# A change to a kernel

A Trainium2 kernel in Tile for eight cores. Each change is traced through the code before it is run; then its result is given, and at the end why.

## The inputs

From the reference program:

~~~python
kernel_name = 'mk_conv_preact_d2_conv_nchw384_ee4bc8'
~~~

The reference program's inputs, by name, type and shape, before any split over the cores:

~~~text
x: bfloat16 [16, 384, 32, 32]
L0_conv_qkv_w: bfloat16 [1152, 384]
L0_conv_proj_w: bfloat16 [384, 384]
L0_conv_proj_b: bfloat16 [384]
L1_conv_Wf: bfloat16 [384, 384]
L1_conv_bf: bfloat16 [384]
L1_conv_Wv: bfloat16 [384, 384]
L1_conv_bv: bfloat16 [384]
L1_conv_Wp: bfloat16 [384, 384]
L1_conv_bp: bfloat16 [384]
L1_conv_sim_alpha: bfloat16 [1]
L1_conv_sim_beta: bfloat16 [1]
~~~

## The kernel

This version passes the check below. Parts that the changes do not touch are left out, as marked.

~~~python
import concourse.bass as bass
import concourse.tile as tile
from concourse import mybir
from concourse.libnrt import (
    PhysicalAddress,
    get_dma_mask_from_physical,
    logical_to_physical_core_id,
)
BF = mybir.dt.bfloat16
F32 = mybir.dt.float32
AF = mybir.ActivationFunctionType
AL = mybir.AluOpType
AX = mybir.AxisListType
ET = mybir.EngineType
CORES = 8
P = 128
C = 384
KT = 3
N = 1024
HN = 512
HD0 = 32
SCALE = HD0 ** -0.5
EPS_GN = 1e-5
EPS2 = 1e-24
ALL = [list(range(CORES))]
def input_shard_spec():
    return {"x": (("core_a", "core_b"), None, None, None)}
def _phys(arm, rank):
    return logical_to_physical_core_id(
        arm.logical - arm.logical % CORES + rank, arm.node_id_4, trn_type="TRN2"
    )
def _bc(ap, axis, n):
    a = ap.unsqueeze(axis)
    shape = list(a.shape)
    shape[axis] = n
    return a.to_broadcast(shape)
class K:
    pass
def kernel(tc, ins, outs):
    nc = tc.nc
    out = outs[0]
    from contextlib import ExitStack
    with ExitStack() as keep, ExitStack() as es:
        _body(tc, nc, ins, out, keep, es)
class Step:
    def __init__(self, fn, pe=0, dve=0, need=0, gap=0, due=None, cols=None):
        self.cols = int(pe * 1.9) if cols is None else cols
        self.fn, self.pe, self.dve, self.need, self.gap, self.due = fn, pe, dve, need, gap, due
class Banks:
    def __init__(self, pool):
        self.pool, self.ids, self.pos = pool, [7], 0
    def use(self, ids):
        self.ids, self.pos = list(ids), 0
    def swap(self, old):
        b = self.ids[self.pos % len(self.ids)]
        rest = [self.ids[(self.pos + 1 + i) % len(self.ids)] for i in range(len(self.ids) - 1)]
        self.use(rest + ([] if old is None else [old]))
        return b
    def _next(self, dtype):
        b = self.ids[self.pos % len(self.ids)]
        self.pos += 1
        w = HN if dtype == F32 else 2 * HN
        return self.pool.tile([P, w], dtype, name=f"b{b}_{w}", offset=b * 2048)
    def full(self, dtype=F32):
        return self._next(dtype)
    def small(self, dtype=F32):
        return self._next(dtype)
class SafeBanks(Banks):
    def __init__(self, pool):
        self.pool = pool
    def _next(self, dtype):
        w = HN if dtype == F32 else 2 * HN
        return self.pool.tile([P, w], dtype, name=f"safe_{w}")
def _body(tc, nc, ins, out, keep, es):
    pool = lambda name, bufs: es.enter_context(tc.sbuf_pool(name=name, bufs=bufs))
    cp = keep.enter_context(tc.sbuf_pool(name="const", bufs=1))
    pp = pool("probs", 4)
    x3 = pool("x3", 3)
    d2 = pool("d2", 2)
    l1 = pool("l1s", 1)
    sp = pool("small", 3)
    psum = es.enter_context(tc.psum_pool(name="ps", bufs=1))
    bk = Banks(psum)
    x = ins["x"]
    hb = nc.sync.partition_id() % 2
    xf = x.rearrange("b (k p) h w -> b p k (h w)", p=P)
    V, A, G, T = nc.vector, nc.scalar, nc.gpsimd, nc.tensor
    g = G
    rounds = []
    for idx, kind in enumerate(("whole", "half", "half")):
        r = K()
        r.idx, r.half, r.safe = idx, kind == "half", False
        r.nch = 1 if r.half else 2
        rounds.append(r)
    last = rounds[-1]
    def load_x(r):
        r.x = x3.tile([P, KT, N], BF, name="x")
        for k in range(KT):
            if r.safe:
                nc.sync.dma_start(
                    r.x[:, k, :],
                    xf[bass.ds(hb * 2 + r.idx, 1), :, k, :].rearrange("b p n -> p (b n)"),
                )
            elif r.half:
                s = 1 + r.idx
                nc.sync.dma_start(r.x[:, k, 0:HN], xf[s, :, k, bass.ds(hb * HN, HN)])
                nc.sync.dma_start(
                    r.x[:, k, HN:N], xf[s, :, k, bass.ds(HN - hb * HN, HN)]
                )
            else:
                nc.sync.dma_start(
                    r.x[:, k, :], xf[bass.ds(hb, 1), :, k, :].rearrange("b p n -> p (b n)")
                )
    load_x(rounds[0])
    wq3 = [d2.tile([P, KT, HN], BF, name="xn1"), d2.tile([P, KT, HN], BF, name="xn1"),
           d2.tile([P, KT, HN], BF, name="f2")]
    wsrc = ins["L0_conv_qkv_w"].rearrange("(t p) c -> p t c", p=P)
    for t in (0, 3, 6, 7, 8, 1, 4, 2, 5):
        nc.sync.dma_start(wq3[t // 3][:, t % 3, 0:C], wsrc[:, t, :])
    names = ("L0_conv_proj_w", "L1_conv_Wf", "L1_conv_Wv", "L1_conv_Wp")
    wn = {}
    for nm, tag in zip(names, ("f", "f", "y", "y")):
        wn[nm] = d2.tile([P, KT, HN], BF, name=tag)
        nc.sync.dma_start(wn[nm][:, :, 0:C], ins[nm].rearrange("(t p) c -> p t c", p=P))
    def vec(nm, eng):
        b = cp.tile([P, KT], BF, name="b_" + nm)
        with nc.allow_non_contiguous_dma(reason="bias vectors"):
            nc.sync.dma_start(b[:], ins[nm].rearrange("(k p) -> p k", p=P))
        f = cp.tile([P, KT], F32, name="f_" + nm)
        eng.tensor_copy(f[:], b[:])
        return f
    ident = cp.tile([P, P], BF, name="ident")
    V.memset(ident[:], 1.0)
# ... lines 134 to 137 left out
    def band(t, pattern, base, mult, width, value):
        V.memset(t, value)
        g.affine_select(
            out=t, in_=t, compare_op=AL.is_ge, fill=0.0, base=base,
            pattern=pattern, channel_multiplier=mult,
        )
        g.affine_select(
            out=t, in_=t, compare_op=AL.is_ge, fill=0.0, base=width - 1 - base,
            pattern=[[-s, n] for s, n in pattern], channel_multiplier=-mult,
        )
    neghalf = cp.tile([P, 32], F32, name="neghalf")
    V.memset(neghalf[:], -0.5)
    ind = cp.tile([P, KT, 32], F32, name="ind")
    band(ind[:], [[P, KT], [-12, 32]], 0, 1, 12, 1.0 / 12.0)
    indT = cp.tile([32, C], F32, name="indT")
    band(indT[:], [[1, C]], 0, -12, 12, 1.0)
    wqkvT = cp.tile([P, KT, 9 * P], BF, name="wqkvT")
    wT = {nm: cp.tile([P, KT, C], BF, name="T_" + nm) for nm in wn}
    pjT, wfT, wvT, wpT = (wT[n] for n in names)
    def tr_w(jobs, act=False):
        ps = bk.full(BF)
        for b, (src, _) in enumerate(jobs):
            for k in range(KT):
                T.transpose(
                    ps[:, b * HN + k * P : b * HN + (k + 1) * P], src[:, k * P : (k + 1) * P], ident[:]
                )
        for b, (_, dst) in enumerate(jobs):
            (A.copy if act else V.tensor_copy)(
                dst, ps[:, b * HN : b * HN + C].rearrange("p (k c) -> p k c", k=KT)
            )
    def tr_qkv(ts, act):
        tr_w([(wq3[t // 3][:, t % 3, 0:C], wqkvT[:, :, t * P : (t + 1) * P]) for t in ts], act)
    def group_aggr(st, nchunk):
        mv = sp.tile([P, KT, 2], F32, name="mv")
        for k in range(KT):
            V.bn_aggr(mv[:, k, :], st[:, k, 0:nchunk, :].rearrange("p n s -> p (n s)"))
        sq = sp.tile([P, KT], F32, name="sq")
        V.tensor_tensor(sq[:], mv[:, :, 0], mv[:, :, 0], op=AL.mult)
        V.tensor_tensor(mv[:, :, 1], mv[:, :, 1], sq[:], op=AL.add)
        return mv
    def group_stats(mv):
        ps = bk.small()
        for k in range(KT):
            T.matmul(
                ps[0:32, 0:2], lhsT=ind[:, k, :], rhs=mv[:, k, :], start=k == 0, stop=k == KT - 1
            )
        gs = sp.tile([32, 2], F32, name="gs")
        V.tensor_copy(gs[:], ps[0:32, 0:2])
        return gs
    def group_rstd(gs, on_pool=True):
        sq = sp.tile([32, 1], F32, name="gsq")
        V.tensor_tensor(sq[:], gs[:, 0:1], gs[:, 0:1], op=AL.mult)
        gr = sp.tile([32, 2], F32, name="gr")
        V.tensor_copy(gr[:, 0:1], gs[:, 0:1])
        va = sp.tile([32, 1], F32, name="va")
        V.scalar_tensor_tensor(va[:], gs[:, 1:2], EPS_GN, sq[:], op0=AL.add, op1=AL.subtract)
        if on_pool:
            g.tensor_tensor(gr[:, 1:2], va[:], neghalf[0:32, 0:1], op=AL.pow)
            return gr
        I32 = mybir.dt.int32
        y = sp.tile([32, 1], F32, name="gy")
        a = sp.tile([32, 1], F32, name="ga")
        V.tensor_scalar(a[:].bitcast(I32), va[:].bitcast(I32), 1, None, op0=AL.logical_shift_right)
        V.tensor_scalar(
            y[:].bitcast(I32), a[:].bitcast(I32), -1.0, float(0x5F3759DF), op0=AL.mult, op1=AL.add
        )
        for it in range(3):
# ... lines 205 to 208 left out
            )
        return gr
    def group_coeffs(gr):
        ps = bk.small()
        for k in range(KT):
            T.matmul(
                ps[:, 2 * k : 2 * k + 2], lhsT=indT[:, k * P : (k + 1) * P], rhs=gr[:],
                start=True, stop=True,
            )
        co = sp.tile([P, KT, 2], F32, name="co")
        V.tensor_copy(co[:], ps[:, 0 : 2 * KT].rearrange("p (k s) -> p k s", k=KT))
        return co
    def bn1(r, k, h):
        if k + h == 0:
            r.st = sp.tile([P, KT, 2, 6], F32, name="st")
        if True:
            V.bn_stats(r.st[:, k, h, :], r.x[:, k, h * HN : (h + 1) * HN])
    def gn1m(r):
        r.mv = group_aggr(r.st, 2)
    def gn1a(r):
        r.gs = group_stats(r.mv)
    def gn1b(r):
        r.gr = group_rstd(r.gs)
    def gn1c(r):
        r.co = group_coeffs(r.gr)
    def xn1(r, k, eng):
        if k == 0:
            r.xn = d2.tile([P, KT, N], BF, name="xn")
        eng.tensor_scalar(
            r.xn[:, k, :], r.x[:, k, :], r.co[:, k, 0:1], r.co[:, k, 1:2],
            op0=AL.subtract, op1=AL.mult,
        )
    def alloc_qkv(r):
        h = "h" if r.half else ""
        pl = d2 if r.half else l1
        r.q = pl.tile([P, KT, r.nch * HN], BF, name="q" + h)
        r.k = x3.tile([P, KT, N], BF, name="k")
        r.v = x3.tile([P, 8, 12, 33], BF, name="v")
        g.memset(r.v[:, :, :, 32:33], 1.0)
        r.on = [None] * r.nch
        r.o = [None] * r.nch
    def qk_proj(r, dst, wt, t, ch, act=False):
        ps = bk.full()
        for k in range(KT):
            T.matmul(
                ps[:], lhsT=wqkvT[:, k, wt * P : (wt + 1) * P],
                rhs=r.xn[:, k, ch * HN : (ch + 1) * HN], start=k == 0, stop=k == KT - 1,
            )
        (A.copy if act else V.tensor_copy)(dst()[:, t, ch * HN : (ch + 1) * HN], ps[:])
    def v_proj(r, mt):
        ps = bk.full()
        for k in range(KT):
            T.matmul(
                ps[:, 0:C], lhsT=r.xn[:, k, mt * P : (mt + 1) * P],
                rhs=wqkvT[:, k, 6 * P : 9 * P], start=k == 0, stop=k == KT - 1,
            )
        V.tensor_copy(r.v[:, mt, :, 0:32], ps[:, 0:C].rearrange("p (h d) -> p h d", h=12))
    FULL = lambda fn, gap=0, due=None: Step(fn, 790, 690, 1, gap, due)
    def qstep(r, t, c):
        return FULL(lambda: qk_proj(r, lambda: r.q, t, t, c), 0, r.first + 24 * t + 96 * c)
    def kstep(r, t, c):
        return FULL(
            lambda: qk_proj(r, lambda: r.k, 3 + t, t, c), 0, r.first + 24 * t + 12 * c
        )
    def vstep(r, m):
        return Step(lambda: v_proj(r, m), 600, 560, 1, 0, r.first + 3 * m + (12 if r.idx == 0 else 4))
    def prep_chain(r):
        c = [Step(lambda: load_x(r), 0, 0, 0, 0)]
        c += [Step(lambda k=k, h=h: bn1(r, k, h), 0, 700, 0, 6 if k + h == 0 else 0) for k in range(KT) for h in range(2)]
        c += [
            Step(lambda: gn1m(r), 0, 600, 0, 0), Step(lambda: gn1a(r), 80, 150, 1, 2),
            Step(lambda: gn1b(r), 0, 250, 0, 0), Step(lambda: gn1c(r), 80, 100, 1, 3),
        ]
        c += [Step(lambda k=k: xn1(r, k, V), 0, 450, 0, 0) for k in range(KT)]
        c += [Step(lambda: alloc_qkv(r))]
        q0 = qstep(r, 0, 0)
        q0.gap = 2
        c += [q0, kstep(r, 0, 0), kstep(r, 0, 1)]
        c += [vstep(r, m) for m in range(8)]
        for t in (1, 2):
            c += [qstep(r, t, 0), kstep(r, t, 0), kstep(r, t, 1)]
        return c
    rcall = cp.tile([P, 16, 12], F32, name="rcall")
    ogrp = K()
    ogrp.n, ogrp.id = 0, None
    def pv(r, ch, gi, m, i, pt, pi):
        if m == 0 and i == 0:
            b = bk.swap(ogrp.id)
            ogrp.id = b
            ogrp.bank = psum.tile([P, HN], F32, name=f"o_ps{b}", offset=b * 2048)
            ogrp.t = ogrp.bank[:, 0:396].rearrange("p (n h d) -> p n h d", n=4, h=3)
        for nt in range(4):
            T.matmul(
                ogrp.t[:, nt, i, :], lhsT=pt[:, pi, nt * P : (nt + 1) * P],
                rhs=r.v[:, m, 3 * gi + i, :], start=m == 0 and i == 0 and nt == 0,
                stop=m == 7, skip_group_check=True,
            )
        if m == 7 and i == 2:
            if gi == 0:
                r.on[ch] = x3.tile([P, 4, C], BF, name="on")
            rc = rcall[:, ogrp.n, :].rearrange("p (n h) -> p n h", n=4)
            ogrp.n += 1
            V.reciprocal(rc, ogrp.t[:, :, :, 32])
            V.tensor_tensor(
                r.on[ch][:, :, gi * 96 : (gi + 1) * 96].rearrange("p n (h d) -> p n h d", h=3),
                ogrp.t[:, :, :, 0:32], _bc(rc, 3, 32), op=AL.mult,
            )
    def warm(n):
        for _ in range(n):
            T.matmul(
                ogrp.bank[:, 396:512], lhsT=ident[:], rhs=wqkvT[:, 0, 0:116], start=False,
                stop=True, skip_group_check=True,
            )
    def o_tr(r, ch, cts, act=False):
        if 0 in cts:
            r.o[ch] = d2.tile([P, KT, HN], BF, name="o")
        ps = bk.full(BF)
        for b, ct in enumerate(cts):
            for nt in range(4):
# ... lines 328 to 330 left out
                )
        n = len(cts)
        (A.copy if act else V.tensor_copy)(
            r.o[ch][:, cts[0] : cts[0] + n, :].rearrange("p c n -> p (c n)"), ps[:, 0 : n * HN]
        )
    def proj_res(r, ch, ot):
        if ot == 0:
            if ch == 0:
                r.x1 = [None] * r.nch
                r.st2 = sp.tile([P, KT, 2, 6], F32, name="st")
            r.x1[ch] = (d2 if ch == 0 else l1).tile([P, KT, HN], BF, name=f"x1_{ch}")
# ... lines 342 to 351 left out
    def bn2(r, ch, ot):
        V.bn_stats(r.st2[:, ot, ch, :], r.x1[ch][:, ot, :])
    def gn2m(r):
        r.mv2 = group_aggr(r.st2, r.nch)
    def gn2a(r):
        r.gs2 = group_stats(r.mv2)
        if r.half:
            gs = r.gs2
            r.peer = sp.tile([32, 2], F32, name="peer")
            with tc.collective(
                replica_groups=ALL, shared_outs=[r.peer[:]], sems=1, alternate_barrier_sems=True
            ) as cc:
                (recv,) = cc.sems
# ... lines 365 to 375 left out
    def gn2b(r):
        gs = r.gs2
        if r.half:
            av = sp.tile([32, 2], F32, name="av")
            V.tensor_tensor(av[:], gs[:], r.peer[:], op=AL.add)
            gs = sp.tile([32, 2], F32, name="gs")
            V.tensor_scalar(gs[:], av[:], 0.5, None, op0=AL.mult)
        r.gr2 = group_rstd(gs, on_pool=r is last)
    def gn2c(r):
        r.co2 = group_coeffs(r.gr2)
    def l1_chain(r, ch, fast=False):
        s = K()
        S = []
        x1 = lambda: r.x1[ch]
        def norm2(k):
            if k == 0:
                s.xn = d2.tile([P, KT, HN], BF, name="xn1")
            V.tensor_scalar(
                s.xn[:, k, :].rearrange("p (f w h) -> p w f h", f=2, w=16),
                x1()[:, k, :].rearrange("p (w f h) -> p w f h", f=2, w=16),
                r.co2[:, k, 0:1], r.co2[:, k, 1:2], op0=AL.subtract, op1=AL.mult,
            )
        def pooled(k):
            if k == 0:
                s.xs = d2.tile([P, KT, 32], F32, name="xs")
                s.xp = d2.tile([P, KT, 32], BF, name="xp")
            v = x1()[:, k, :].rearrange("p (a w f h b) -> p f a h w b", a=4, w=4, f=2, b=4)
            for f in range(2):
                V.tensor_reduce(
                    s.xs[:, k, f * 16 : (f + 1) * 16].rearrange("p (a h) -> p a h", a=4),
                    v[:, f], axis=AX.XY, op=AL.add,
                )
        def pooled2():
            V.tensor_scalar(s.xs[:], s.xs[:], 1.0 / 16.0, None, op0=AL.mult)
            for k in range(KT):
                V.tensor_scalar(
                    s.xs[:, k, :], s.xs[:, k, :], r.co2[:, k, 0:1], r.co2[:, k, 1:2],
                    op0=AL.subtract, op1=AL.mult,
                )
            V.tensor_copy(s.xp[:], s.xs[:])
        def fproj(dt):
            if dt == 0:
                s.f = d2.tile([P, KT, HN], BF, name="f")
                s.f2 = d2.tile([P, KT, HN], BF, name="f2")
# ... lines 420 to 428 left out
            else:
                V.tensor_scalar(s.f[:, dt, :], ps[:], bf_[:, dt : dt + 1], None, op0=AL.add)
                g.tensor_tensor(s.f2[:, dt, :], s.f[:, dt, :], s.f[:, dt, :], op=AL.mult)
        def xtr(g2):
            if g2 == 0:
                s.xT = d2.tile([P, 4, C], BF, name="xT")
            ps = bk.full(BF)
            for b in range(2):
                gi = 2 * g2 + b
                for k in range(KT):
                    T.transpose(
                        ps[:, b * HN + k * P : b * HN + (k + 1) * P],
                        s.xn[:, k, gi * P : (gi + 1) * P], ident[:],
                    )
            (A.copy if fast else V.tensor_copy)(
# ... lines 444 to 446 left out
        def centers():
# ... lines 448 to 454 left out
            s.cen = d2.tile([P, KT, 32], F32, name="cen")
# ... lines 456 to 459 left out
            s.c2 = d2.tile([P, KT, 32], F32, name="c2")
            V.tensor_tensor(s.c2[:], s.cen[:], s.cen[:], op=AL.mult)
        def norms():
            ps = bk.small()
            for k in range(KT):
                T.matmul(
                    ps[0:8, 32:64], lhsT=hm32[:, k, :], rhs=s.c2[:, k, :], start=k == 0, stop=k == KT - 1
                )
            for gi in range(4):
                for k in range(KT):
                    T.matmul(
                        ps[:, gi * 8 : gi * 8 + 8], lhsT=s.f2[:, k, gi * P : (gi + 1) * P],
                        rhs=hmb[:, k, :], start=k == 0, stop=k == KT - 1,
                    )
            s.nq = sp.tile([P, 64], F32, name="nq")
            V.memset(s.nq[:, 32:64], 1.0)
            V.tensor_scalar(s.nq[0:8, 32:64], ps[0:8, 32:64], EPS2, None, op0=AL.max)
            V.tensor_scalar(s.nq[:, 0:32], ps[:, 0:32], EPS2, None, op0=AL.max)
        def newton(it):
            I32 = mybir.dt.int32
            if it == 0:
                s.ny = sp.tile([P, 64], F32, name="ny")
                s.na = sp.tile([P, 64], F32, name="na")
                V.tensor_scalar(
                    s.na[:].bitcast(I32), s.nq[:].bitcast(I32), 1, None, op0=AL.logical_shift_right
                )
                V.tensor_scalar(
# ... lines 487 to 495 left out
        def centers2():
            ps = bk.small()
            for k in range(KT):
                T.matmul(
                    ps[:, k * 32 : k * 32 + 32], lhsT=hmT[:, k * P : (k + 1) * P], rhs=s.rcn,
                    start=True, stop=True,
                )
            cen = d2.tile([P, KT, 2, 16], F32, name="cenn")
# ... lines 504 to 507 left out
            s.cbd = d2.tile([P, KT, 2, 8, 16], BF, name="cbd")
# ... lines 509 to 514 left out
        def sims():
            ps = bk.full()
            for gi in range(4):
                for k in range(KT):
                    T.matmul(
                        ps[:, gi * P : (gi + 1) * P], lhsT=s.f[:, k, gi * P : (gi + 1) * P],
                        rhs=s.cbd[:, k, gi // 2].rearrange("p h m -> p (h m)"),
                        start=k == 0, stop=k == KT - 1,
                    )
            s.sg = d2.tile([P, HN], F32, name="sg")
            V.tensor_tensor(v3(s.sg), v3(ps), _bc(s.rt, 2, 16), op=AL.mult)
        def tanh():
            A.activation(s.sg[:], s.sg[:], AF.Tanh, bias=abh[:, 1:2], scale=abh[:, 0:1])
        def arg1():
            V.tensor_scalar(s.sg[:], s.sg[:], 0.5, 0.5, op0=AL.mult, op1=AL.add)
            s.mx = sp.tile([P, 32], F32, name="mx")
            V.tensor_reduce(s.mx[:], v3(s.sg), axis=AX.X, op=AL.max)
        def arg2():
            s.eq = d2.tile([P, HN], BF, name="eq")
            V.tensor_tensor(v3(s.eq), v3(s.sg), _bc(s.mx[:], 2, 16), op=AL.is_equal)
            s.wr = d2.tile([P, HN], BF, name="wr")
            V.tensor_tensor(v3(s.wr), v3(s.eq), _bc(ramp[:], 1, 32), op=AL.mult)
        def arg3():
            s.wm = sp.tile([P, 32], F32, name="wm")
            V.tensor_reduce(s.wm[:], v3(s.wr), axis=AX.X, op=AL.max)
        def arg4():
            V.tensor_tensor(v3(s.eq), v3(s.wr), _bc(s.wm[:], 2, 16), op=AL.is_equal)
            s.w = d2.tile([P, 4, P], BF, name="w")
            V.tensor_tensor(
                s.w[:].rearrange("p g (h m) -> p (g h) m", m=16), v3(s.eq), _bc(s.mx[:], 2, 16),
                op=AL.mult,
            )
        def wtrans():
            ps = bk.small(BF)
            for gi in range(4):
                T.transpose(ps[:, gi * P : (gi + 1) * P], s.w[:, gi, :], ident[:])
            s.wt = d2.tile([P, HN], BF, name="wt")
            (A.copy if fast else V.tensor_copy)(s.wt[:], ps[:, 0:HN])
        def xagg(cts):
            if 0 in cts:
                s.xa = d2.tile([P, KT, 2 * P], BF, name="xa")
# ... lines 556 to 578 left out
            if len(cts) == 1:
                s1 = sp.tile([P, 2], F32, name="s1")
                V.tensor_scalar(s1[:], ps[:, 256:258], 1.0, None, op0=AL.add)
                s.ri = sp.tile([P, 2], F32, name="ri")
                V.reciprocal(s.ri[:], s1[:])
        def agg(dts):
            if 0 in dts:
                s.abd = d2.tile([P, KT, 2 * P], BF, name="abd")
# ... lines 587 to 599 left out
        def gmat(f):
# ... lines 601 to 608 left out
            s.gs[f] = d2.tile([P, C], BF, name="gs_")
# ... lines 610 to 612 left out
        def outp(ot):
            if ot == 0:
                s.y = d2.tile([P, KT, HN], BF, name="y")
# ... lines 616 to 627 left out
        def sims_f(f):
            if f == 0:
                s.sg = d2.tile([P, HN], F32, name="sg")
                s.eq = d2.tile([P, HN], BF, name="eq")
                s.wr = d2.tile([P, HN], BF, name="wr")
                s.w = d2.tile([P, 4, P], BF, name="w")
                s.wt = d2.tile([P, HN], BF, name="wt")
                s.mx = sp.tile([P, 32], F32, name="mx")
                s.wm = sp.tile([P, 32], F32, name="wm")
                s.xa = d2.tile([P, KT, 2 * P], BF, name="xa")
                s.abd = d2.tile([P, KT, 2 * P], BF, name="abd")
                s.ri = sp.tile([P, 2], F32, name="ri")
# ... lines 640 to 669 left out
        def agg_f(f):
# ... lines 671 to 704 left out
            s1 = sp.tile([P, 1], F32, name="s1f")
# ... lines 706 to 708 left out
        def outp_f(ot):
            if ot == 0:
                s.y = d2.tile([P, KT, HN], BF, name="y")
# ... lines 712 to 747 left out
        S += [Step(lambda: xtr(0), 400, 550, 1, cols=0), Step(lambda: newton(2), 0, 700, 0, 1)]
        S += [Step(lambda: xtr(1), 400, 550, 1, cols=0), Step(lambda: newton(3), 0, 700, 0, 1)]
        S += [Step(centers2, 80, 1000, 1, 1), Step(sims, 800, 600, 1, 2)]
        S += [Step(tanh, 0, 0, 0, 2), Step(arg1, 0, 1200, 0, 2), Step(arg2, 0, 1200, 0, 0)]
        S += [Step(arg3, 0, 600, 0, 0), Step(arg4, 0, 1200, 0, 1)]
        S += [Step(wtrans, 270, 350, 1, 1, cols=0)]
        S += [
            Step(lambda q=q: xagg(q), 280 * len(q), 450 * len(q), 1, cols=512 * len(q))
            for q in ((0, 1), (2,))
        ]
        S += [
            Step(lambda q=q: agg(q), 400 * len(q), 430 * len(q), 1, 1 if 0 in q else 0)
            for q in ((0, 1), (2,))
        ]
        S += [Step(lambda q=q: gmat(q), 600, 550, 1, 1 if q == 0 else 0) for q in range(2)]
        S += [Step(lambda o=o: outp(o), 270, 800, 1, 1 if o == 0 else 0) for o in range(KT)]
        S += [Step(lambda: (send_all if r.safe else send)(r, ch, s))]
        return S
    def send(r, ch, s):
        pieces = [(k, k + 1) for k in range(KT)] if r is last else [(0, KT)]
        lands = [
            nc.dram_tensor(f"land_{r.idx}_{ch}_{a}", [CORES, P, (b - a) * HN], BF) for a, b in pieces
        ]
        of = out.rearrange("b (k p) h w -> b p k (h w)", p=P)
        def dst(rank, a, b):
            pair, half = rank // 2, rank % 2
            if r.half:
                n, c = 4 * pair + 1 + r.idx, half
            else:
                n, c = 4 * pair + half, ch
            return of[n, :, a:b, c * HN : (c + 1) * HN]
        def dst2(par, k):
            n, c = (1 + r.idx, par) if r.half else (par, ch)
            return of[n::4, :, k, c * HN : (c + 1) * HN].rearrange("b p n -> p b n")
        for a, b in pieces:
            nc.sync.dma_start(dst(0, a, b), s.y[:, a:b, :])
        with tc.collective(
            replica_groups=ALL, shared_outs=[t[:, :, :] for t in lands], sems=len(pieces),
            alternate_barrier_sems=True,
        ) as cc:
            for arm in tc.SwitchCoreId([ET.Pool, ET.SP]):
# ... lines 789 to 798 left out
                else:
# ... lines 800 to 804 left out
                    for (a, b), land, recv in zip(pieces, lands, cc.sems):
                        cc.wait_inc(recv, n, acquire=[land[:, :, :]])
                        for k in range(a, b):
                            lk = land[:, :, (k - a) * HN : (k - a + 1) * HN]
                            for par in range(2):
                                q = lk.rearrange("(r two) p n -> two p r n", two=2)[par]
                                d = dst2(par, k)
                                nc.sync.dma_start(
                                    d if par else d[:, 1:, :], q if par else q[:, 1:, :]
                                )
    def send_all(r, ch, s):
        every = gp.tile([P, CORES, KT * HN], BF, name="every")
        with tc.collective(
            replica_groups=ALL, shared_outs=[every[:]], sems=1, alternate_barrier_sems=True
        ) as cc:
            (recv,) = cc.sems
# ... lines 821 to 827 left out
        for k in range(KT):
            nc.sync.dma_start(
                of[r.idx :: 2, :, k, ch * HN : (ch + 1) * HN].rearrange("b p n -> p b n"),
                ev[:, :, k, :],
            )
    def guard_local():
        lo = cp.tile([P, 192], BF, name="lo")
        rc = rcall[:].rearrange("p a b -> p (a b)")
        V.tensor_scalar(lo[:], rc, 1e-30, None, op0=AL.is_ge)
        V.scalar_tensor_tensor(lo[:], rc, 1e20, lo[:], op0=AL.is_le, op1=AL.mult)
        okp = sp.tile([P, 1], F32, name="okp")
        V.tensor_reduce(okp[:], lo[:], axis=AX.X, op=AL.min)
        late_consts.okp = okp
    def guard_exchange():
        ps = bk.small()
        okb = sp.tile([P, 1], BF, name="okb")
        V.tensor_copy(okb[:], late_consts.okp[:])
        T.matmul(ps[0:1, 0:1], lhsT=okb[:], rhs=ones1[:], start=True, stop=True)
        mine = cp.tile([1, 1], F32, name="mine")
        V.tensor_copy(mine[:], ps[0:1, 0:1])
        every = cp.tile([1, CORES, 1], F32, name="evok")
        with tc.collective(
            replica_groups=ALL, shared_outs=[every[:]], sems=1, alternate_barrier_sems=True
        ) as cc:
            (recv,) = cc.sems
# ... lines 853 to 856 left out
        tot = sp.tile([1, 1], F32, name="tot")
        V.tensor_reduce(tot[:], every[:].rearrange("p r f -> p (r f)"), axis=AX.X, op=AL.add)
        bad = cp.tile([1, 1], mybir.dt.int32, name="bad")
        V.tensor_scalar(bad[:], tot[:], -1.0, float(CORES * P), op0=AL.mult, op1=AL.add)
        late_consts.bad = bad
    def safe_attn(r, ch):
        r.on[ch] = x3.tile([P, 4, C], BF, name="on")
        for nt in range(4):
            n0 = ch * HN + nt * P
            for hd in range(12):
                j, t = 32 * (hd % 4), hd // 4
                sps = psum.tile([P, N], F32, name="ssafe")
                for mh in range(2):
                    T.matmul(
                        sps[:, mh * HN : (mh + 1) * HN], lhsT=r.q[j : j + 32, t, n0 : n0 + P],
                        rhs=r.k[j : j + 32, t, mh * HN : (mh + 1) * HN], start=True, stop=True,
                    )
                mx = sp.tile([P, 1], F32, name="smx")
                V.tensor_reduce(mx[:], sps[:], axis=AX.X, op=AL.max)
                nm = sp.tile([P, 1], F32, name="snm")
                V.tensor_scalar(nm[:], mx[:], -SCALE, None, op0=AL.mult)
                pr = pp.tile([P, N], BF, name="psafe")
                A.activation(pr[:], sps[:], AF.Exp, bias=nm[:], scale=SCALE)
                tp = psum.tile([P, N], BF, name="tsafe")
                for m in range(8):
                    T.transpose(tp[:, m * P : (m + 1) * P], pr[:, m * P : (m + 1) * P], ident[:])
                pt = pp.tile([P, N], BF, name="ptsafe")
                A.copy(pt[:], tp[:])
                ops = psum.tile([P, HN], F32, name="osafe")
                for m in range(8):
                    T.matmul(
                        ops[:, 0:33], lhsT=pt[:, m * P : (m + 1) * P], rhs=r.v[:, m, hd, :],
                        start=m == 0, stop=m == 7,
                    )
                rc = sp.tile([P, 1], F32, name="src")
                V.reciprocal(rc[:], ops[:, 32:33])
                V.tensor_scalar(
                    r.on[ch][:, nt, hd * 32 : (hd + 1) * 32], ops[:, 0:32], rc[:], None, op0=AL.mult
                )
    def safe_round(idx):
        r = K()
        r.idx, r.half, r.safe, r.nch, r.first = idx, False, True, 2, 0
        load_x(r)
        for k in range(KT):
# ... lines 901 to 909 left out
        for t in range(KT):
            for c in range(2):
                qk_proj(r, lambda: r.q, t, t, c)
                qk_proj(r, lambda: r.k, 3 + t, t, c)
        for m in range(8):
            v_proj(r, m)
        for ch in range(2):
# ... lines 917 to 926 left out
        for ch in range(2):
            for st in l1_chain(r, ch):
                st.fn()
    r0 = rounds[0]
    from contextlib import ExitStack
    man = ExitStack()
# ... lines 933 to 936 left out
    for k in range(KT):
        for h in range(2):
            bn1(r0, k, h)
    alloc_qkv(r0)
    for ts in ((0, 3), (6, 7), (8, 1), (4,)):
        tr_qkv(ts, True)
    gn1m(r0)
    gn1a(r0)
    gn1b(r0)
    gn1c(r0)
    for k in range(KT):
        xn1(r0, k, V)
    qk_proj(r0, lambda: r0.q, 0, 0, 0, act=True)
    qk_proj(r0, lambda: r0.k, 3, 0, 0)
    late_consts = K()
    hm32 = cp.tile([P, KT, 8], F32, name="hm32")
    hmb = cp.tile([P, KT, 8], BF, name="hmb")
    hmT = cp.tile([8, C], F32, name="hmT")
    ones1 = cp.tile([P, 1], BF, name="ones1")
    ramp = cp.tile([P, 16], BF, name="ramp")
    bvg = cp.tile([P, C], F32, name="bvg")
    abh = cp.tile([P, 2], F32, name="abh")
    ab = cp.tile([P, 2], BF, name="ab")
    with nc.allow_non_contiguous_dma(reason="scalars"):
        nc.sync.dma_start(ab[:, 0:1], ins["L1_conv_sim_alpha"][:].partition_broadcast(P))
        nc.sync.dma_start(ab[:, 1:2], ins["L1_conv_sim_beta"][:].partition_broadcast(P))
    band(hm32[:], [[P, KT], [-48, 8]], 0, 1, 48, 1.0)
    g.tensor_copy(hmb[:], hm32[:])
# ... lines 965 to 973 left out
    def mk_bvg():
        bvbd = d2.tile([P, KT, 8, 16], BF, name="abd")
        for k in range(KT):
            V.tensor_scalar(
                bvbd[:, k], _bc(hmb[:, k, :], 2, 16), bv_[:, k : k + 1], None, op0=AL.mult
            )
        ps = bk.full()
        for k in range(KT):
            T.matmul(
                ps[:, 0:C], lhsT=bvbd[:, k].rearrange("p h m -> p (h m)"), rhs=wpT[:, k, :],
                start=k == 0, stop=k == KT - 1,
            )
        V.tensor_copy(bvg[:], ps[:, 0:C])
    units = []
    for r in rounds:
        r.first = len(units)
        for ch in range(r.nch):
            for gi in range(4):
                for m in range(8):
                    for i in range(3):
                        units.append((r, ch, gi, m, i))
    slots, i = [], 0
    while i < len(units):
        w = 3 if len(slots) % 2 == 0 else 2
        slots.append((i, units[i : i + w]))
        i += w
    chains = []
    class Chain:
        def __init__(self, steps, start, then=None):
            self.steps, self.at, self.then = list(steps), start, then
            if self.steps:
                self.at += self.steps[0].gap
        def take(self, slot):
            st = self.steps.pop(0)
            st.chain = self
            if self.steps:
                self.at = slot + self.steps[0].gap
            return st
    s0 = [kstep(r0, 0, 1)] + [vstep(r0, m) for m in range(8)]
    s0 += [kstep(r0, 1, 0), qstep(r0, 1, 0), kstep(r0, 1, 1)]
    s0 += [Step(lambda: tr_qkv((2, 5), False), 400, 650, 1, cols=0)]
    s0 += [kstep(r0, 2, 0), qstep(r0, 2, 0), kstep(r0, 2, 1)]
    s0 += [qstep(r0, t, 1) for t in range(KT)]
    chains.append(Chain(s0, 0))
    prep = prep_chain(rounds[1])
    c1 = Chain(prep, 1)
    chains.append(c1)
    chains.append(
        Chain(
            [
                Step(
                    lambda js=js: tr_w(
                        [(wn[nm][:, t, 0:C], wT[nm][:, :, t * P : (t + 1) * P]) for nm, t in js]
                    ),
                    400, 650, 1, cols=0,
                )
                for js in zip(*[iter([(nm, t) for nm in names for t in range(KT)])] * 2)
            ]
            + [Step(mk_bvg, 600, 900, 1, 1)],
            12,
        )
    )
    prep = prep_chain(rounds[2])
    for st in prep:
        st.gap += 1 if st.need else 0
    c2 = Chain(prep, 45)
    chains.append(c2)
    def post_steps(r, ch):
        p = [
            Step(lambda c=c: o_tr(r, ch, c), 270 * len(c), 350 * len(c), 1, cols=0)
            for c in ((0, 1), (2,))
        ]
        for ot in range(KT):
            p.append(FULL(lambda ot=ot: proj_res(r, ch, ot), 1 if ot == 0 else 0))
            p.append(Step(lambda ot=ot: bn2(r, ch, ot), 0, 650))
        if ch == r.nch - 1:
            p += [
                Step(lambda: gn2m(r), 0, 600, 0, 0), Step(lambda: gn2a(r), 80, 150, 1, 2),
                Step(lambda: gn2b(r), 0, 400, 0, 3 if r.half else 0),
                Step(lambda: gn2c(r), 80, 100, 1, 3),
            ]
        return p
    pvq = []
    prev_cols = 0
    debt, hold = [0], [-1]
    BUDGET, WARM = (420, 680), 900
    spent_pe = spent_dve = 0.0
    bk.use([5, 7, 6])
    def start_l1(rr):
        for c in range(rr.nch):
            chains.append(Chain(l1_chain(rr, c), cur[0] + 1 + 2 * c))
    def pvs(si):
        n = 0
        while pvq and pvq[0][0] <= si and n < 6:
            a = pvq.pop(0)[1]
            pv(*a)
            n += 1
            rr, ch, gi, m, i = a[:5]
            if m == 7 and i == 2:
                debt[0] += 800
                hold[0] = si
                if gi == 3 and rr is not last:
                    fin = (lambda rr=rr: start_l1(rr)) if ch == rr.nch - 1 else None
                    chains.insert(0, Chain(post_steps(rr, ch), si + 1, then=fin))
                if gi == 2 and rr is last:
                    chains.insert(0, Chain([Step(lambda: o_tr(rr, 0, (0, 1)), 540, 700, 1, cols=0)], si + 2))
    cur = [0]
    for si, (u0, us) in enumerate(slots):
        cur[0] = si
        for c in chains:
            while any(st.due is not None and st.due < u0 + len(us) for st in c.steps):
                c.take(si).fn()
        early = si < 6
        wid = 3 if si % 2 == 0 else 2
        s_ps = psum.tile([P, wid, HN], F32, name=f"s{wid}", offset=(si % 2) * 6144)
        for p, (r, ch, gi, m, i) in enumerate(us):
            hd = 3 * gi + i
            j = hd % 4
            T.matmul(
                s_ps[:, p, :], lhsT=r.k[32 * j : 32 * j + 32, hd // 4, m * P : (m + 1) * P],
                rhs=r.q[32 * j : 32 * j + 32, hd // 4, ch * HN : (ch + 1) * HN], start=True, stop=True,
            )
        pt = pp.tile([P, wid, HN], BF, name=f"p{wid}")
        A.activation(pt[:, 0 : len(us)], s_ps[:, 0 : len(us)], AF.Exp, scale=SCALE)
        lag = 6 if si < 6 else 2
        for p, u in enumerate(us):
            pvq.append((si + lag, (*u, pt, p)))
        cols = used = 0
        spent_pe = max(spent_pe - BUDGET[wid - 2], -900)
        spent_dve = max(spent_dve - (1250 if wid == 3 else 850) + debt[0], -1500)
        debt[0] = 0
        picks = []
        for c in list(chains):
            while (
                c.steps and c.at <= si
                and used + c.steps[0].need <= (1 if hold[0] == si - 1 else 2)
                and (c.steps[0].pe == 0 or spent_pe < (2000 if early else 300))
                and (c.steps[0].dve == 0 or spent_dve < (2000 if early else 600))
            ):
                st = c.take(si)
                picks.append(st)
                used += st.need
                cols += st.cols
                spent_pe += st.pe
                spent_dve += st.dve
        pvs(si)
        for st in picks:
            if st.need:
                st.fn()
        for st in picks:
            if not st.need:
                st.fn()
        for c in list(chains):
            if not c.steps and c.then is not None:
                c.then()
        chains = [c for c in chains if c.steps]
        if si > 8 and cols + prev_cols < WARM:
            add = min(10, (WARM - cols - prev_cols + 115) // 116)
            warm(add)
            cols += 116 * add
        prev_cols = cols
    man.close()
    while pvq:
        pv(*pvq.pop(0)[1])
    rest = [st for c in chains for st in c.steps]
    bk.use([7, 5, 0, 1, 2, 3, 4])
    r = last
    pools, chain = l1_chain(r, 0, fast=True)
    o_tr(r, 0, (2,), act=True)
    r.x1 = [d2.tile([P, KT, HN], BF, name="x1_0")]
    r.st2 = sp.tile([P, KT, 2, 6], F32, name="st")
    pss = []
    for ot in range(KT):
        ps = bk.full()
        pss.append(ps)
        T.matmul(ps[:], lhsT=ident[:], rhs=r.x[:, ot, 0:HN], start=True, stop=False)
        for k in range(2):
            T.matmul(
# ... lines 1152 to 1154 left out
    for ot in range(KT):
        ps = pss[ot]
        T.matmul(
            ps[:], lhsT=pjT[:, 2, ot * P : (ot + 1) * P], rhs=r.o[0][:, 2, :], start=False, stop=True
        )
        A.activation(r.x1[0][:, ot, :], ps[:], AF.Identity, bias=pb[:, ot : ot + 1])
# ... lines 1161 to 1164 left out
    chain = pools + [Step(lambda: gn2b(r)), Step(lambda: gn2c(r)), Step(guard_exchange)] + chain
    while chain or rest:
        for _ in range(3):
            if rest:
# ... lines 1169 to 1171 left out
    bad = nc.values_load(
        late_consts.bad[0:1, 0:1],
        skip_runtime_bounds_check_because="the value is only compared with 0",
    )
    es.close()
    with tc.If(bad != 0):
        with ExitStack() as es2:
            pool = lambda name, bufs: es2.enter_context(tc.sbuf_pool(name=name, bufs=bufs))
            pp, x3, d2, l1 = pool("probs2", 2), pool("x32", 1), pool("d22", 2), pool("l1s2", 1)
            sp, gp = pool("small2", 2), pool("gather", 1)
            psum = es2.enter_context(tc.psum_pool(name="ps2", bufs=1))
            bk = SafeBanks(psum)
            for idx in range(2):
                safe_round(idx)
~~~

## The check

Each version is built for the chip and then run in the instruction-level simulator with its race detector on. The run must end, and the outputs must be finite and agree with the reference within bounds. A version can fail by a data race, a semaphore race, a deadlock, NaN or inf, wrong values, a read of memory that it has not written, or a refusal by the build. The simulator fills memory that was never written with NaN and refuses most reads of bytes that still belong to an earlier tile. Tile gives a tile its slot at its first write; tiles of one tag take their slots in the order in which the code first writes them, while other ready work may be reordered; a deadlock over slots is found when the kernel is built. The race detector takes semaphore waits and drains, with what follows from them, as order. Queue order serves between TensorE's matmuls and transposes, except in the row-tile case below; on another engine it does not order a compute instruction's write after an earlier compute instruction's read, whatever the distance. It also counts as data races, when nothing orders them, two engines on one PSUM bank and 32-partition quadrant, reads included; two matmuls from different row tiles of one tiling mode into one bank and quadrant; and two Pool instructions in which different Q7 cores both read or both write the same 16 partitions, the cores being counted from each operand's start partition. A wait on an engine's compute instruction covers its earlier compute instructions. Most reads of SBUF or PSUM bytes last written under another tensor's name are refused, padding included.

## Change 1, to the kernel above

~~~diff
--- before.py
+++ after.py
@@ -74,7 +74,7 @@
 def _body(tc, nc, ins, out, keep, es):
     pool = lambda name, bufs: es.enter_context(tc.sbuf_pool(name=name, bufs=bufs))
     cp = keep.enter_context(tc.sbuf_pool(name="const", bufs=1))
-    pp = pool("probs", 4)
+    pp = pool("probs", 3)
     x3 = pool("x3", 3)
     d2 = pool("d2", 2)
     l1 = pool("l1s", 1)
@@ -246,6 +246,7 @@
         r.v = x3.tile([P, 8, 12, 33], BF, name="v")
         g.memset(r.v[:, :, :, 32:33], 1.0)
         r.on = [None] * r.nch
+        r.dk, r.dq = None, [None] * r.nch
         r.o = [None] * r.nch
     def qk_proj(r, dst, wt, t, ch, act=False):
         ps = bk.full()
@@ -288,6 +289,25 @@
         for t in (1, 2):
             c += [qstep(r, t, 0), kstep(r, t, 0), kstep(r, t, 1)]
         return c
+    def has_dup(r, ch, gi):
+        return r.idx > 0 or ch > 0 or gi > 1
+    def dup(r, ch, gi):
+        fr = 32 * ((3 * gi + 3) % 4)
+        if r.dk is None:
+            r.dk = d2.tile([P, 3, 2, P], BF, name="dk")
+        if r.dq[ch] is None:
+            r.dq[ch] = d2.tile([P, 3, HN], BF, name="dq")
+        for i in range(3):
+            hd = 3 * gi + i
+            j, t = 32 * (hd % 4), hd // 4
+            nc.sync.dma_start(
+                r.dq[ch][fr : fr + 32, i, :], r.q[j : j + 32, t, ch * HN : (ch + 1) * HN]
+            )
+            if ch == 0 or not has_dup(r, 0, gi):
+                kv = r.k[j : j + 32, t, :].rearrange("p (a m n) -> p a m n", a=2, m=4)
+                nc.sync.dma_start(r.dk[fr : fr + 32, i, :, :], kv[:, :, i + 1, :])
+    def dupstep(r, ch, gi):
+        return Step(lambda: dup(r, ch, gi), 0, 0, 0, 0, r.first + 96 * ch + 24 * gi - 8)
     rcall = cp.tile([P, 16, 12], F32, name="rcall")
     ogrp = K()
     ogrp.n, ogrp.id = 0, None
@@ -992,11 +1012,7 @@
                 for m in range(8):
                     for i in range(3):
                         units.append((r, ch, gi, m, i))
-    slots, i = [], 0
-    while i < len(units):
-        w = 3 if len(slots) % 2 == 0 else 2
-        slots.append((i, units[i : i + w]))
-        i += w
+    slots = [(i, units[i : i + 4]) for i in range(0, len(units), 4)]
     chains = []
     class Chain:
         def __init__(self, steps, start, then=None):
@@ -1012,8 +1028,10 @@
     s0 = [kstep(r0, 0, 1)] + [vstep(r0, m) for m in range(8)]
     s0 += [kstep(r0, 1, 0), qstep(r0, 1, 0), kstep(r0, 1, 1)]
     s0 += [Step(lambda: tr_qkv((2, 5), False), 400, 650, 1, cols=0)]
-    s0 += [kstep(r0, 2, 0), qstep(r0, 2, 0), kstep(r0, 2, 1)]
-    s0 += [qstep(r0, t, 1) for t in range(KT)]
+    s0 += [kstep(r0, 2, 0), qstep(r0, 2, 0), kstep(r0, 2, 1), dupstep(r0, 0, 2), dupstep(r0, 0, 3)]
+    for t in range(KT):
+        s0 += [qstep(r0, t, 1), dupstep(r0, 1, t)]
+    s0 += [dupstep(r0, 1, 3)]
     chains.append(Chain(s0, 0))
     prep = prep_chain(rounds[1])
     c1 = Chain(prep, 1)
@@ -1030,13 +1048,15 @@
                 for js in zip(*[iter([(nm, t) for nm in names for t in range(KT)])] * 2)
             ]
             + [Step(mk_bvg, 600, 900, 1, 1)],
-            12,
+            8,
         )
     )
+    for r, at in ((rounds[1], 25), (rounds[2], 49)):
+        chains.append(Chain([dupstep(r, 0, gi) for gi in range(4)], at))
     prep = prep_chain(rounds[2])
     for st in prep:
         st.gap += 1 if st.need else 0
-    c2 = Chain(prep, 45)
+    c2 = Chain(prep, 28)
     chains.append(c2)
     def post_steps(r, ch):
         p = [
@@ -1056,7 +1076,7 @@
     pvq = []
     prev_cols = 0
     debt, hold = [0], [-1]
-    BUDGET, WARM = (420, 680), 900
+    BUDGET, WARM = (820, 1600), 1300
     spent_pe = spent_dve = 0.0
     bk.use([5, 7, 6])
     def start_l1(rr):
@@ -1064,7 +1084,7 @@
             chains.append(Chain(l1_chain(rr, c), cur[0] + 1 + 2 * c))
     def pvs(si):
         n = 0
-        while pvq and pvq[0][0] <= si and n < 6:
+        while pvq and pvq[0][0] <= si and n < 8:
             a = pvq.pop(0)[1]
             pv(*a)
             n += 1
@@ -1083,24 +1103,29 @@
         for c in chains:
             while any(st.due is not None and st.due < u0 + len(us) for st in c.steps):
                 c.take(si).fn()
-        early = si < 6
-        wid = 3 if si % 2 == 0 else 2
-        s_ps = psum.tile([P, wid, HN], F32, name=f"s{wid}", offset=(si % 2) * 6144)
+        early = si < 4
+        s3 = psum.tile([P, 3, HN], F32, name="s3", offset=0)
+        sb = 3 + si % 2
+        s1 = psum.tile([P, HN], F32, name=f"s1_{sb}", offset=sb * 2048)
         for p, (r, ch, gi, m, i) in enumerate(us):
             hd = 3 * gi + i
-            j = hd % 4
-            T.matmul(
-                s_ps[:, p, :], lhsT=r.k[32 * j : 32 * j + 32, hd // 4, m * P : (m + 1) * P],
-                rhs=r.q[32 * j : 32 * j + 32, hd // 4, ch * HN : (ch + 1) * HN], start=True, stop=True,
-            )
-        pt = pp.tile([P, wid, HN], BF, name=f"p{wid}")
-        A.activation(pt[:, 0 : len(us)], s_ps[:, 0 : len(us)], AF.Exp, scale=SCALE)
-        lag = 6 if si < 6 else 2
+            j, t = 32 * (hd % 4), hd // 4
+            ka = r.k[j : j + 32, t, m * P : (m + 1) * P]
+            qa = r.q[j : j + 32, t, ch * HN : (ch + 1) * HN]
+            if p == 3 and has_dup(r, ch, gi):
+                fr = 32 * ((3 * gi + 3) % 4)
+                ka, qa = r.dk[fr : fr + 32, i, m // 4, :], r.dq[ch][fr : fr + 32, i, :]
+            T.matmul(s3[:, p, :] if p < 3 else s1[:], lhsT=ka, rhs=qa, start=True, stop=True)
+        p3 = pp.tile([P, 3, HN], BF, name="p3")
+        A.activation(p3[:], s3[:], AF.Exp, scale=SCALE)
+        p1 = pp.tile([P, 1, HN], BF, name="p1")
+        A.activation(p1[:, 0], s1[:], AF.Exp, scale=SCALE)
+        lag = 2 if si < 3 else 1
         for p, u in enumerate(us):
-            pvq.append((si + lag, (*u, pt, p)))
+            pvq.append((si + lag, (*u, p3, p) if p < 3 else (*u, p1, 0)))
         cols = used = 0
-        spent_pe = max(spent_pe - BUDGET[wid - 2], -900)
-        spent_dve = max(spent_dve - (1250 if wid == 3 else 850) + debt[0], -1500)
+        spent_pe = max(spent_pe - BUDGET[0], -900)
+        spent_dve = max(spent_dve - BUDGET[1] + debt[0], -1500)
         debt[0] = 0
         picks = []
         for c in list(chains):
@@ -1127,7 +1152,7 @@
             if not c.steps and c.then is not None:
                 c.then()
         chains = [c for c in chains if c.steps]
-        if si > 8 and cols + prev_cols < WARM:
+        if si > 5 and cols + prev_cols < WARM:
             add = min(10, (WARM - cols - prev_cols + 115) // 116)
             warm(add)
             cols += 116 * add
~~~

### Trace

1. The hunks, in order.
- `pool("probs", 3)`: slots per tag of `pp` go from 4 to 3.
- `r.dk, r.dq = None, [None] * r.nch`: new fields, set in `alloc_qkv`.
- `has_dup`, `dup`, `dupstep`: new d2 tags `dk` ([P,3,2,128] BF) and `dq` ([P,3,512] BF), filled by SP DMAs from `r.q` and `r.k`.
- `slots`: four units each.
- `s0`: gains dup steps.
- The weight chain starts at 8. New dup chains start at 25 (round 1) and 49 (round 2). `c2` starts at 28.
- `BUDGET, WARM = (820, 1600), 1300`, and up to 8 pv per slot.
- Slot body: `s3` on banks 0-2, `s1_3`/`s1_4` on bank 3 or 4, tags `p3`/`p1`, lag 2 then 1, `early` below 4.
- Warm-up from slot 6.

2. Slots and shapes. There are 192+96+96 = 384 units, so 96 full slots, and `p3[:]` is always covered. A (ch, gi) group has 24 units, six slots. Position p=3 has in-group index 3, 7, 11, 15, 19, 23, so (m,i) = (1,0), (2,1), (3,2), (5,0), (6,1), (7,2). `kv[:, :, i + 1, :]` copies blocks i+1 and 4+i+1, and `m // 4` selects 0,0,0,1,1,1. The values match.

3. Quadrants. For gi=0 the heads sit on rows 0, 32, 64 and fr is 96. For gi=1 the rows are 96, 0, 32 and fr=64. For gi=2 they are 64, 96, 0 and fr=32; for gi=3 they are 32, 64, 96 and fr=0. Each gi fills its own quadrant of `dk` and `dq`, and both matmul operands start at fr. Where no dup exists, p=3 repeats the row of p=0. Do row tiles meet in one bank? p=0,1,2 write banks 0,1,2 and p=3 writes 3 or 4; `bk.use([5, 7, 6])` keeps the rest apart. Different row tiles never share a bank here.

4. Probability slots. `p3` of slot 4 needs the tile of slot 1, whose pv is emitted at slot 3 (1+2). Slot 5 needs slot 2's, emitted at 4. Three slots suffice without a cycle. Space: probs goes from 4·(3072+2048)=20480 to 3·(3072+1024)=12288 bytes, while `dk` and `dq` add 2·1536+2·3072=9216. That is 1 KiB of growth; the full total cannot be formed from the printed lines.

5. Are the operands of each `dup` written when it is traced? In `s0`, `dupstep(r0, 0, 2)` follows `kstep(r0, 2, 1)` in one chain, and `for st in picks: if st.need: st.fn()` runs before steps with need 0. Those dups come after their writers.

6. The round 1 dups are in a chain of their own: `for r, at in ((rounds[1], 25), (rounds[2], 49))`. Their steps have pe=0, dve=0, need=0, gap=0, so at slot 25 the `while` condition admits all four at once. Nothing ties them to `c1`. The question is how far `c1` is by slot 25, so the picker must be run by hand. P is `spent_pe`, D is `spent_dve`, each lowered at the start of a slot.

7. Slots 0 to 6.
- Slot 0 (`hold` is -1, so limit 1): k01; P=-30.
- Slot 1: `due` 6 forces load and the first bn1 of `c1` and of `c2`. Then v0, v1 and four bn1 of `c1`; P=350, D=2420.
- Slot 2: v2, v3, the last bn1; P=730, D=2640.
- Slot 3: v4, v5; P=1110, D=2160.
- Slot 4: v6; P=890, D=1120.
- Slot 5: v7, `gn1m` of `c1`; P=670. `gn1a` is at 7.
- Slot 6: k10 and q10 are forced without charge; k11; P=640; two bn1 of `c2`, D=1170. pv of unit 23 sets hold=6 and debt 800.

8. Slots 7 to 17.
- 7 (limit 1): `tr_qkv((2, 5))`; P=220.
- 8: k20, q20; P=980.
- 9: k21, dups (0,2) and (0,3); P=950.
- 10, 11, 12: q01, q11, q21, each followed by its free dups; P=920, 890, 860. `gn1a` has pe=80 and P is at least 300 after `s0`, so `c1` stays.
- 13 (limit 1): `gn1a`, `gn1b`; `gn1c` at 16.
- 14 and 15: two weight transposes each; P=100, 80.
- 16: `gn1c`, three `xn1`, `alloc_qkv(r1)`; q0 at 18; a fifth weight transpose; P=-260.
- 17: the sixth weight transpose and `gn1a` of `c2`; P=-420.

9. Slots 18 to 24, `c1` projecting at FULL=790 or v=600 against 820 per slot.
- 18: q(0,0), k(0,0); P=680.
- 19 (limit 1): k(0,1); P=650.
- 20: v0; P=430.
- 21: v1, v2; P=810.
- 22: v3; P=590.
- 23: v4; P=370.
- 24: v5, v6; P=750. pv of unit 95 (slot 23, lag 1) sets hold=24 and inserts `post_steps` at the head for slot 25.

10. Slot 25, limit 1. P=-70; `o_tr` takes the one need. `c1` still holds v7 and the whole tail `for t in (1, 2): c += [qstep(r, t, 0), kstep(r, t, 0), kstep(r, t, 1)]`. Could `due` have forced that tail? Its earliest value is 192+24 = 216, slot 54, and v7 is due at 192+21+4 = 217. Nothing is forced at slot 25, where the bound is 104. The margin is seven projection steps, so a small slip in the arithmetic above would not change this.

11. The dup chain now runs. `dup(r1, 0, 0)` reads t=0 only, written at slots 18 and 19. `dup(r1, 0, 1)` takes head 4: j=0, t=1, and reads `r.q[0:32, 1, 0:512]` and `r.k[0:32, 1, :]`, which no traced instruction has written. gi=2 and gi=3 read only t=1 and t=2. `r1.q` is the first tile of tag `qh`, and `r1.k` the second of tag `k` with three slots, so no earlier tile of these tags left data there.

12. Does Tile's dependency tracking repair this? It derives order from accesses already traced. The later `qk_proj` copies become writes after the DMA's reads, so they are placed behind those reads. The DMA therefore reads never-written bytes on every legal schedule. The stale copies would next feed p=3 matmuls of slots 54 to 71.

13. Remaining places. `dq` of round 1 takes r0 ch0's slot, whose last reader is the p=3 matmul of slot 23, traced before slot 25. Round 0's v tiles precede their pv: v5 is emitted at slot 3 and first read at slot 4, v7 at 5 and read at 6. k11 (slot 6) precedes unit 36 in slot 9. The round 2 dup chain at slot 49 has the same missing tie to `c2`; it is not needed for the finding.

14. Weighing. The row mapping, banks and slot reuse hold. The certain fault is the round 1 dup chain at slot 25, whose DMAs copy `r1.q` and `r1.k` at t=1 and t=2 before any write. The forecast is a refused read of never-written memory; NaN on the way is the same fault seen one step later.

Verdict before the run: it reads memory that it has not written, or goes out of bounds (chance of passing: 6 in 100).

### Result

The version read memory that it had not written, or went out of bounds.

~~~text
concourse.bass_interp.WorkerFailure: Worker process crashed during simulation: 1 (exit code 1), 2 (exit code 1), 3 (exit code 1), 4 (exit code 1), 5 (exit code 1), 6 (exit code 1), 7 (exit code 1), 8 (exit code 1)
Worker 1 raised RuntimeError: Attempt to read data for sbuf tensor k_964 (id: 101) accessed memory that's uninitialized
(The other workers' errors are in this exception's `raised`, and on stderr.)
~~~

## Trying a fix

Steps 10 to 12 found it: `k_964` is likely `r1.k`, copied into `r.dk` at slot 25. A repair must place each dup behind its writers, round 2's too (step 13); this one is also to keep slots 25 and 49 as lower bounds for the copies. The tail of `prep_chain` gives both.

~~~diff
--- before.py
+++ after.py
@@ -46,4 +46,5 @@
     def __init__(self, fn, pe=0, dve=0, need=0, gap=0, due=None, cols=None):
         self.cols = int(pe * 1.9) if cols is None else cols
+        self.floor = 0
         self.fn, self.pe, self.dve, self.need, self.gap, self.due = fn, pe, dve, need, gap, due
 class Banks:
@@ -289,4 +290,5 @@
         for t in (1, 2):
             c += [qstep(r, t, 0), kstep(r, t, 0), kstep(r, t, 1)]
+        c += [dupstep(r, 0, gi) for gi in range(4)]
         return c
     def has_dup(r, ch, gi):
@@ -308,5 +310,7 @@
                 nc.sync.dma_start(r.dk[fr : fr + 32, i, :, :], kv[:, :, i + 1, :])
     def dupstep(r, ch, gi):
-        return Step(lambda: dup(r, ch, gi), 0, 0, 0, 0, r.first + 96 * ch + 24 * gi - 8)
+        st = Step(lambda: dup(r, ch, gi), 0, 0, 0, 0, r.first + 96 * ch + 24 * gi - 8)
+        st.floor = (0, 25, 49)[r.idx]
+        return st
     rcall = cp.tile([P, 16, 12], F32, name="rcall")
     ogrp = K()
@@ -1024,5 +1028,5 @@
             st.chain = self
             if self.steps:
-                self.at = slot + self.steps[0].gap
+                self.at = max(slot + self.steps[0].gap, self.steps[0].floor)
             return st
     s0 = [kstep(r0, 0, 1)] + [vstep(r0, m) for m in range(8)]
@@ -1052,6 +1056,4 @@
         )
     )
-    for r, at in ((rounds[1], 25), (rounds[2], 49)):
-        chains.append(Chain([dupstep(r, 0, gi) for gi in range(4)], at))
     prep = prep_chain(rounds[2])
     for st in prep:
~~~

Each chain is consumed in order, and a slot emits its projections before its free steps, so every copy is traced after all writers of `r.q` and `r.k`. The dues 184 and 280 force unfinished chains at slots 46 and 70, before first use at 48 and 72. The floors keep the copies of rounds 1 and 2 from being taken before slots 25 and 49. No tile is added. The remaining risk is a second fault in the four-unit slots, hidden by the crash. Chance of passing: 66 in 100.

The patched version passed the check.

The run confirms that with the copies behind their writers the version passes; it does not test the round 2 tie or the floors 25 and 49 alone, and the patched version was not run on a chip. The patch cures the fault and keeps the four-unit slots. It gives up the early copy for a head group whose slices are ready: all four copies of a round now wait for the whole of `prep_chain`, v steps included. A narrower order would put each dup step behind the last projection that it reads, as `s0` does (not run).

Two sentences of the try need correction. The tail of `prep_chain` gives only the order behind the writers; the lower bounds 25 and 49 come from `floor`. And "after all writers of `r.q` and `r.k`" holds for rounds 1 and 2; in round 0 a copy is traced after the writers of the slices that it reads, while later `qstep(r0, t, 1)` steps still write other parts of `r0.q`.

## Why change 1 failed

The rule that decides the case, a refusal to read unwritten memory, comes from the check and the message. Before the change the score matmuls read `r.q` and `r.k` directly, and the `due` values forced the writers first. `dk` had a free slot while round 1's `dq` took over a used one, so the k copy could run first. A chip would be harmed: by the code, stale bytes enter the p=3 scores (not run).

The trace in hindsight. The forecast was right, by the true cause. Steps 6 and 9 to 11 decided it; recounting the picker gives the same state of `c1` at slot 25.

Steps 7 and 8 are false in part. By the signature of `Step`, the 6 in `prep_chain` is the `gap` of the first bn1, not a `due`, so nothing of `c1` or `c2` is forced in slot 1. `c1` takes its load in slot 1, its bn1 steps in slots 7 to 11 and `gn1m` in slot 11; `c2` takes nothing before slot 28. The D values of step 7 and the `c2` picks of both steps are therefore wrong, and slot 17 ends at P=-500, not -420. In slots 10 to 12 the bn1 steps, `gn1m` and the gap of `gn1a` hold `c1` back, not P. `gn1a` still falls in slot 13, and slot 18 starts from the floor of -900 either way, so step 9 stands.

Step 3 is false in "Different row tiles never share a bank here": in slot 0 p=0 is head 0 (row 0) and in slot 1 p=0 is unit 4, head 1 (row 32), both in bank 0, parted by the exp's read.

Step 12's "slots 54 to 71" starts one slot early: slot 54's p=3 is head 3, t=0, already written; the first stale one is slot 55, head 4.

The first result settles that tracking does not repair the order. Step 13's round 2 doubt was not run alone; the patched version closes it by putting those copies at the tail of `c2`.

To carry over. When a change adds copies of a tile's slices in a separate scheduling chain, check that each copy is traced after the steps writing those slices: compare its earliest slot with the slots in which the writers are taken, which `due` only bounds from above, or put the copy behind them in their own chain. A later-traced write is ordered behind the read.
